# A change to a kernel

A Trainium2 kernel in raw Bass. Each change is traced through the code before it is run; then its result is given, and at the end why.

## The inputs

The reference program's inputs, by name, type and shape:

~~~text
x: float32 [2, 512, 128]
cond_1024: float32 [2, 128]
mask_BxS_bk0: bool [2, 512]
L0_cond_wi: float32 [128, 128]
L0_cond_ni: float32 [128]
L0_cond_wf: float32 [128, 128]
L0_cond_nf: float32 [128]
L0_cond_wg: float32 [128, 128]
L0_cond_ng: float32 [128]
L0_cond_wo: float32 [128, 128]
L0_cond_no_: float32 [128]
L0_cond_gn: float32 [128]
L0_cond_wm1: float32 [1024, 128]
L0_cond_nm1: float32 [128]
L0_cond_wm2: float32 [128, 512]
L0_cond_nm2: float32 [512]
L0_cond_wa0: float32 [128, 128]
L0_cond_na0: float32 [128]
L0_cond_wa1: float32 [1152, 128]
L0_cond_na1: float32 [128]
L0_cond_wa2: float32 [128, 576]
L0_cond_na2: float32 [576]
L0_cond_wa3: float32 [768, 128]
L0_cond_ba3: float32 [768]
L0_cond_na3: float32 [128]
L0_cond_wr: float32 [768]
L0_cond_wa4: float32 [768, 768]
L0_cond_ba4: float32 [768]
L0_cond_na4: float32 [768]
L1_cond_w_qkv: float32 [128, 384]
L1_cond_w_proj: float32 [128, 128]
L1_cond_b_proj: float32 [128]
L1_cond_w_fc1: float32 [128, 512]
L1_cond_b_fc1: float32 [512]
L1_cond_w_fc2: float32 [512, 128]
L1_cond_b_fc2: float32 [128]
L1_cond_w_ada: float32 [128, 768]
L1_cond_b_ada: float32 [768]
L2_cond_ada_w: float32 [128, 384]
L2_cond_ada_b: float32 [384]
L2_cond_ssm_w1: float32 [128, 128]
L2_cond_ssm_b1: float32 [128]
L2_cond_ssm_w2: float32 [128, 128]
L2_cond_ssm_b2: float32 [128]
L2_cond_bwd_w1: float32 [128, 128]
L2_cond_bwd_b1: float32 [128]
L2_cond_bwd_w2: float32 [128, 128]
L2_cond_bwd_b2: float32 [128]
L2_cond_ffada_w: float32 [128, 384]
L2_cond_ffada_b: float32 [384]
L2_cond_ff_w1: float32 [128, 256]
L2_cond_ff_b1: float32 [256]
L2_cond_ff_w2: float32 [256, 128]
L2_cond_ff_b2: float32 [128]
L3_cond_Wqkv: float32 [128, 384]
L3_cond_Wproj: float32 [128, 128]
L3_cond_bproj: float32 [128]
L3_cond_W1: float32 [128, 512]
L3_cond_b1: float32 [512]
L3_cond_W2: float32 [512, 128]
L3_cond_b2: float32 [128]
L3_cond_g1: float32 [128]
L3_cond_be1: float32 [128]
L3_cond_g2: float32 [128]
L3_cond_be2: float32 [128]
L3_cond_Wada: float32 [128, 768]
L3_cond_bada: float32 [768]
~~~

## The kernel

This version passes the check below. Parts that the changes do not touch are left out, as marked.

~~~python
import concourse.bass as bass
from concourse import mybir
from contextlib import ExitStack
F32, BF16, U8 = mybir.dt.float32, mybir.dt.bfloat16, mybir.dt.uint8
ACT = mybir.ActivationFunctionType
ALU = mybir.AluOpType
AX = mybir.AxisListType
B, S, D = 2, 512, 128
TB = S // 128
NH, HD = 16, D // 16
HG = 4
ADA = 576
# ... lines 13 to 17 left out
PIECES = (0, 0, 0, 1, 1, 2)
# ... lines 19 to 30 left out
ATT_W = {"ada": 0, "qkv": 768, "proj": 1152, "fc1": 1280, "fc2": 1792}
# ... lines 32 to 37 left out
def build(nc, x_in, out, wa_in, w0_in, w1_in, w2_in, w3_in, row0_in, rowa_in, rowg_in, col_in, mask_in, c_in, ident_in,
          cmask_in, inv_in, sel_in, fill_in):
    with ExitStack() as ctx:
# ... lines 41 to 43 left out
        def sem(name):
            if name not in sems:
                sems[name] = ctx.enter_context(nc.semaphore(name))
            return sems[name]
        x_tok = sb("x_tok", [128, B * TB, D])
        xn = sb("xn", [128, B * TB, D])
        hT = sb("hT", [128, B, S])
# ... lines 51 to 57 left out
        at = NWA + NW0
# ... lines 59 to 84 left out
        bank = [p[:, :] for p in PS]
        st6 = sb("st6", [128, 8, 6])
        mv = sb("mv", [128, 8, 2])
        rstd = sb("rstd", [128, 8])
# ... lines 89 to 93 left out
        cs = hT[0:2].rearrange("p b t -> p (b t)")[:, 0:OUT6]
# ... lines 95 to 114 left out
        WG0 = ((w1, ATT_W["proj"]), (w1, ATT_W["fc2"]), (w2, L2_W["w2"]), (w2, L2_W["f2"]), (w3, ATT_W["proj"]),
               (w3, ATT_W["fc2"]))
# ... lines 117 to 132 left out
        o_tok = xn[:, :, :].rearrange("p t (h e) -> p t h e", h=NH)
# ... lines 134 to 142 left out
        def tiles(b):
            return range(TB * b, TB * b + TB)
        def bt(b):
            return slice(TB * b, TB * b + TB)
        def wide(ap, n=TB):
            return ap.rearrange("p (o k) -> p o k", o=1).broadcast_to([128, n, ap.shape[1]])
        def per_token(ap, k=D):
            return ap.rearrange("p (t o) -> p t o", o=1).broadcast_to([128, ap.shape[1], k])
        def bank3(i):
            return bank[i].rearrange("p (t d) -> p t d", d=D)
        PARTS = ([(4, wa_f, WA_AT[4] + i * 1152, 1152, WA_AT[4] + i * 1152) for i in range(4)]
                 + [(5 + j, w0_f, W0_AT[j], W0_N[j], NWA + W0_AT[j]) for j in range(6)])
        LAYERS = {1: (w1, ATT_W), 2: (w2, L2_W), 3: (w3, ATT_W)}
        NORMS = [(1, 0, 1e-5), (1, 2, 1e-5), (2, 0, 1e-6), (2, 2, 1e-6), (3, 0, 1e-5), (3, 2, 1e-5)]
        MLPS = {1: dict(w=w1, at=ATT_W["fc1"], n=4, bias=COL["b1_1"], func=ACT.Gelu),
                2: dict(w=w2, at=L2_W["w1"], n=2, bias=COL["b1_2a"], func=ACT.Gelu),
                3: dict(w=w2, at=L2_W["f1"], n=2, bias=COL["b1_2f"], func=ACT.Gelu_apprx_tanh),
                5: dict(w=w3, at=ATT_W["fc1"], n=4, bias=COL["b1_3"], func=ACT.Gelu)}
        SEQ = ((0, "att", 1), (1, "mlp", 1), (2, "mlp", 2), (3, "mlp", 3), (4, "att", 3), (5, "mlp", 5))
        def max_steps(causal):
            steps = []
            for qt in range(TB):
                w = 128 * (qt + 1) if causal else S
                hb = max(1, 512 // w) if causal else 1
                hb = 2 if hb == 3 else min(hb, HG)
# ... lines 168 to 178 stand in the diff
        RING = (0, 1, 7)
        def schedule(n):
            maxima = [("max", u, i) for u in range(8) for i in range(n)]
            at, slots = 0, [[]]
# ... lines 183 to 201 stand in the diff
                    slots[-1].append(("out", s // 8 - 1))
                if s in EARLY:
                    slots[-1].append((EARLY[s], 0))
            slots.append([("out", 7), ("o_turn", 1), ("proj", 1), ("norm", 1)])
            return slots
        def ring_place(n_max, item):
            ring_items = [x for slot in schedule(n_max) for x in slot if x[0] not in OUTSIDE]
            return ring_items.index(item)
        @block.sync
        def _(sp):
            def load(dst, src, name):
                sp.dma_start(dst, src).then_inc(sem(name), 16)
            load(crow[:], c_in, "ld_cond")
            load(rowa, rowa_in, "ld_cond")
            load(col[:], col_in, "ld_col")
            load(inv[:], inv_in, "ld_const")
            load(sel[:], sel_in, "ld_const")
            load(ident[:], ident_in, "ld_const")
            load(cmask[:], cmask_in, "ld_const")
            load(wa_f[:, 0:WA_AT[4]], wa_in[:, 0:WA_AT[4]], "ld_wa")
            load(x_tok[:], x_in.rearrange("b (t p) d -> p (b t) d", p=128), "ld_x")
            load(wa_f[:, WA_AT[4]:NWA], wa_in[:, WA_AT[4]:NWA], "ld_wa4")
            load(w0_f, w0_in, "ld_w0")
            load(row0[:], row0_in.broadcast_to([128, ROW0_N]), "ld_row0")
            load(w1[:], w1_in, "ld_w123")
            load(rowg[:], rowg_in.broadcast_to([128, ROWG_N]), "ld_w123")
            load(w2[:], w2_in, "ld_w123")
            load(w3[:], w3_in, "ld_w123")
            load(maskb[:], mask_in, "ld_w123")
            sp.wait_ge(sem("tern"), len(PARTS))
            sp.wait_ge(sem("params_rows"), 1)
            q_and_k = NH * B * S
            for at in (0, q_and_k):
                load(big[KROWS:MROW, at:at + q_and_k], fill_in[0:1, :].broadcast_to([MROW - KROWS, NH * B * S]), "filled")
            load(big[MROW:MROW + 3, q_and_k:], fill_in[1:2, :].broadcast_to([3, NH * B * S]), "filled")
            for a, (layer, causal) in enumerate(((1, False), (3, True))):
                def stack(b, i0, i1):
                    for i in range(i0, i1):
                        qk, j = i // len(PIECES), i % len(PIECES)
                        if j == 0:
                            sp.wait_ge(sem(f"a{a}_split"), 2 * b + qk + 1)
                        dst, piece = ((QZ, PIECES[j]), (KZ, PIECES_K[j]))[qk]
                        sp.dma_start(dst[HD * j:HD * j + HD, :, b, :],
# ... lines 245 to 253 stand in the diff
            for b in range(B):
                sp.wait_ge(sem("x_done"), b + 1)
                sp.dma_start(out[b].rearrange("(t p) d -> p t d", p=128), x_tok[:, bt(b)]).then_inc(sem("stored"), 16)
            sp.wait_ge(sem("stored"), 16 * B)
        @block.gpsimd
        def _(pool):
            link = chained(pool, "pool_chain")
            def inv_root(dst, src, wait, count, done, n):
                pool.wait_ge(sem(wait), count)
                nc.gpsimd.tensor_tensor(dst, src, half[0:src.shape[0], 0:n], ALU.pow).then_inc(sem(done), 1)
            link(nc.gpsimd.memset(half[:], -0.5))
            nc.gpsimd.memset(ones[:], 1.0).then_inc(sem("ones"), 1)
            for k in range(6):
                if k in (2, 4):
                    b = k // 2 - 1
                    inv_root(rstd[:, bt(b)], var[:, bt(b)], "ln_a", b + 1, "ln_a_root", TB)
                inv_root(cst[:, 2:3], cst[:, 1:2], "c_ms", k + 1, "c_root", 1)
            def root(stage, b):
                inv_root(rstd[:, bt(b)], var[:, bt(b)], stage, b + 1, stage + "_root", TB)
            for b in range(B):
                root("ms_a", b)
            pool.wait_ge(sem("ld_w123"), 16 * 5)
            pool.wait_ge(sem("gates"), 3)
            for n, (w, at, k, layer, which) in enumerate((
                    (w1, ATT_W["proj"], 1, 0, 0), (w1, ATT_W["fc2"], 4, 0, 1), (w2, L2_W["w2"], 2, 1, 0),
                    (w2, L2_W["f2"], 2, 1, 1), (w3, ATT_W["proj"], 1, 2, 0), (w3, ATT_W["fc2"], 4, 2, 1))):
                if n == 2:
                    link(nc.gpsimd.tensor_tensor(rowg[:, 8 * D:9 * D], rowg[:, 8 * D:9 * D], rowg[:, 12 * D:13 * D], ALU.add))
                src = w[:, at:at + k * D].rearrange("p (c d) -> p c d", c=k)
                for b in (1, 0):
                    dst = wg1[:, WG1_AT[n]:WG1_AT[n] + k * D].rearrange("p (c d) -> p c d", c=k) if b else src
                    link(nc.gpsimd.tensor_tensor(dst, src, wide(gbc[:, layer, b, which], k), ALU.mult))
                    last = nc.gpsimd.tensor_tensor(gbc[:, layer, b, which], gbc[:, layer, b, which],
# ... lines 287 to 306 left out
            def add_bias(n, b):
                pool.wait_ge(sem("n_xn"), B * n + b + 1)
                if n == 2:
                    for t in tiles(b):
                        link(nc.gpsimd.tensor_scalar(junk[:, 0:D], gate_bias(n, b), maskf[:, t:t + 1], None, ALU.mult))
                        last = nc.gpsimd.tensor_tensor(x_tok[:, t], x_tok[:, t], junk[:, 0:D], ALU.add)
                        link(last)
                    pool.sem_inc(sem("n_bias"), 1)
                else:
                    nc.gpsimd.tensor_tensor(x_tok[:, bt(b)], x_tok[:, bt(b)], wide(gate_bias(n, b)),
                                            ALU.add).then_inc(sem("n_bias"), 1)
            def n_root(n, b):
                inv_root(rstd[:, bt(b)], var[:, bt(b)], "n_var", B * n + b + 1, "n_root", TB)
            for n, kind, layer in SEQ:
                for b in range(B):
                    if (n, b) in ((1, 0), (5, 0)):
                        continue
                    n_root(n, b)
                    if n != 2:
                        add_bias(n, b)
                    if n == 0 and b == 0:
                        pool.wait_ge(sem("hqT_ps"), B * TB)
                        link(nc.gpsimd.memset(scr[:, 4096:8192], 0.0))
                        for k in range(B):
                            nc.gpsimd.memset(V[k][:, :, :, 8:16], 1.0).then_inc(sem("v_ready"), 1)
                if kind == "att":
                    a = 0 if layer == 1 else 1
                    n_max = len(max_steps(layer == 3))
                    for u in range(8):
                        m = nm[:, u % 2]
                        pool.wait_ge(sem(f"a{a}_max"), n_max * (u + 1))
                        link(nc.gpsimd.tensor_copy(nm3[:, u % 2, 0], m))
                        link(nc.gpsimd.tensor_tensor(nmr[:], m, nm3[:, u % 2, 0], ALU.subtract))
                        link(nc.gpsimd.tensor_copy(nm3[:, u % 2, 1], nmr[:]))
# ... lines 341 to 349 stand in the diff
                        add_bias(n, b)
        @block.vector
        def _(dve):
            v = nc.vector
            link = chained(dve, "dve_chain")
            def ternary(j, w, at, n, to):
                for lo in range(0, n, 1152):
                    m = min(1152, n - lo)
                    src, dst = w[:, at + lo:at + lo + m], tern[:, to + lo:to + lo + m]
                    v.tensor_scalar(dst, src, wsc[:, j:j + 1], 0.5, ALU.mult, ALU.is_gt)
                    link(v.tensor_scalar(below[:, 0:m], src, wsc[:, j:j + 1], -0.5, ALU.mult, ALU.is_lt))
                    link(v.tensor_tensor(dst, dst, below[:, 0:m], ALU.subtract))
            def weight_scales(k, j0, j1):
                dve.wait_ge(sem("wtotal"), k)
                s = slice(j0, j1)
                link(v.tensor_copy(mean[:, s], bank[7][:, s]))
                if k == 2:
                    link(v.tensor_tensor(mean[:, 4:5], mean[:, 4:5], bank[7][:, 11:12], ALU.add))
                link(v.tensor_tensor(mean[:, s], mean[:, s], inv[:, s], ALU.mult))
                link(v.tensor_scalar(mean[:, s], mean[:, s], 1e-5, None, ALU.max))
                v.tensor_scalar(m127[:, s], mean[:, s], 1.0 / 127.0, None, ALU.mult)
                link(v.reciprocal(wsc[:, s], mean[:, s]))
            v.memset(magic[:, 0:1], MAGIC).then_inc(sem("magic"), 1)
            v.memset(magic[:, 1:2], -MAGIC).then_inc(sem("magic"), 1)
            dve.wait_ge(sem("ld_const"), 64)
# ... lines 375 to 397 left out
            def norm_stats(b, eps, done):
                for t in tiles(b):
                    last = v.bn_stats(st6[:, t], x_tok[:, t])
                link(last)
                for t in tiles(b):
                    last = v.bn_aggr(mv[:, t], st6[:, t])
                link(last)
                v.tensor_scalar(var[:, bt(b)], mv[:, bt(b), 1], eps, None, ALU.add).then_inc(sem(done), 1)
            def normed(b, wait, count):
                dve.wait_ge(sem(wait), count)
                for t in tiles(b):
                    last = v.tensor_scalar(xn[:, t], x_tok[:, t], mv[:, t, 0:1], rstd[:, t:t + 1],
                                           ALU.subtract, ALU.mult)
# ... lines 411 to 415 left out
            def stats_rows(src, n, eps, fill, k):
# ... lines 417 to 421 left out
            def bit_rows(src, n, name, j, fill):
# ... lines 423 to 425 left out
                link(v.tensor_tensor(cv[:, 0:n], src, row(name, n), ALU.mult))
                link(v.tensor_reduce(cst[:, 3:4], cv[:, 0:n], AX.X, ALU.max, apply_absolute_value=True))
                stats_rows(src, n, 1e-8, fill, k)
# ... lines 429 to 437 left out
                last = v.tensor_scalar(cqT[:, 0:2 * full], bank[0][:, 0:2 * full], MAGIC, None, ALU.subtract)
                if nch > full:
                    last = v.tensor_scalar(cqT[0:64, 2 * full:2 * nch], bank[0][0:64, 2 * full:2 * nch], MAGIC, None,
                                           ALU.subtract)
# ... lines 442 to 501 left out
            def modulated(b, wait, at, done):
# ... lines 503 to 508 left out
                link(v.tensor_tensor(mx[:, bt(b)], xn[:, bt(b)], wide(rows[:, at + D:at + 2 * D]), ALU.mult))
                v.tensor_tensor(mx[:, bt(b)], mx[:, bt(b)], wide(rows[:, at:at + D]), ALU.add).then_inc(sem(done), 1)
            def mean_square(b, wait, src, n, eps, done):
                dve.wait_ge(sem(wait), b + 1)
                v.tensor_scalar(var[:, bt(b)], src, 1.0 / n, eps, ALU.mult, ALU.add).then_inc(sem(done), 1)
# ... lines 514 to 527 left out
            def amax(b, m, src):
                return v.tensor_reduce(q4[:, 0, m, bt(b)], src, AX.X, ALU.max, apply_absolute_value=True)
            def ints(b, m, wait, count, bk, done):
                dve.wait_ge(sem(wait), count)
                v.tensor_scalar(qT[:, m, b], bank[bk], MAGIC, None, ALU.subtract).then_inc(sem(done), 1)
            def gated_add(b, m, wait, bk, at):
                if wait:
                    dve.wait_ge(sem(wait), b + 1)
                for i, t in enumerate(tiles(b)):
# ... lines 537 to 539 left out
                return v.tensor_tensor(x_tok[:, bt(b)], x_tok[:, bt(b)], mx[:, bt(b)], ALU.add)
# ... lines 541 to 545 left out
            def a_factors(b):
                dve.wait_ge(sem("ms_a_root"), b + 1)
                factors(b, slice(0, 3), slice(WI, WI + 3), rstd[:, bt(b)], "fac_a")
# ... lines 549 to 559 left out
            def scan(b):
                dve.wait_ge(sem("fT"), b + 1)
                v.tensor_tensor_scan(oT[:, b], hT[:, b], bank[4 * b], 0.0, ALU.mult, ALU.add).then_inc(sem("scan"), 1)
# ... lines 563 to 570 left out
            def u_mean_square(b):
                s = bt(b)
                dve.wait_ge(sem("ms_o_root"), b + 1)
                link(v.tensor_copy(rr[:, 1, s], rstd[:, s]))
# ... lines 575 to 578 left out
            def o_factors(b):
                s = bt(b)
                dve.wait_ge(sem("ms_u_root"), b + 1)
                link(v.tensor_tensor(rr[:, 1, s], rr[:, 1, s], rstd[:, s], ALU.mult))
# ... lines 583 to 586 left out
            def b_product(b):
                dve.wait_ge(sem("mx_b"), b + 1)
                link(v.tensor_tensor(xn[:, bt(b)], mx[:, bt(b)], wide(row0[:, ROW0["nm1"]:ROW0["nm1"] + D]), ALU.mult))
                link(amax(b, 0, xn[:, bt(b)]))
            def b_factors(b):
                dve.wait_ge(sem("ms_b_root"), b + 1)
                factors(b, 0, WM1, rstd[:, bt(b)], "fac_b")
# ... lines 594 to 601 left out
            def h_mean_square(b):
                s = bt(b)
                dq = q4[:, 4, 0, s]
                dve.wait_ge(sem("ss_h"), TB * (b + 1))
                link(v.tensor_tensor(ssq[:, 3, s], ssq[:, 3, s], dq, ALU.mult))
                link(v.tensor_tensor(ssq[:, 3, s], ssq[:, 3, s], dq, ALU.mult))
                v.tensor_scalar(var[:, s], ssq[:, 3, s], 1.0 / 512, 1e-8, ALU.mult, ALU.add).then_inc(sem("ms_h"), 1)
            def h_factors(b):
                s = bt(b)
                dve.wait_ge(sem("ms_h_root"), b + 1)
                link(v.tensor_tensor(rr[:, 2, s], q4[:, 4, 0, s], rstd[:, s], ALU.mult))
                factors(b, 1, WM2, rr[:, 2, s], "fac_h")
            def h_ints(t):
                dve.wait_ge(sem("hqT_ps"), t + 1)
                if t >= 2:
                    dve.wait_ge(sem("h_out"), t - 1)
                v.tensor_scalar(hqT[:, t % 2], bank[t % 2], MAGIC, None, ALU.subtract).then_inc(sem("hqT"), 1)
            def norm(n, b):
                norm_stats(b, NORMS[n][2], "n_var")
                n_normed(n, b)
            def h_residual(b):
                dve.wait_ge(sem("h_out"), TB * (b + 1))
                link(gated_add(b, 1, None, 6 + b, 5 * D))
                norm_stats(b, NORMS[0][2], "n_var")
            def n_normed(n, b):
# ... lines 627 to 632 stand in the diff
                dve.wait_ge(sem(f"a{a}_mid"), 2 * b + qk + 1)
                v.tensor_tensor(spl[:, qk, 2, b], resid[:, qk], spl[:, qk, 1, b], ALU.subtract).then_inc(sem(f"a{a}_split"), 1)
            def split_qk(a, b):
                less_high(a, b, 0)
                less_high(a, b, 1)
                low(a, b, 0)
                low(a, b, 1)
            def values(a, b):
                dve.wait_ge(sem(f"a{a}_v"), b + 1)
                if a == 0 and b == 0:
                    dve.wait_ge(sem("v_ready"), 2)
                v.tensor_copy(V[b][:, :, :, 0:8].rearrange("p t h e -> p (t h) e"),
                              bank[V_BANKS[b]].rearrange("p (t e) -> p t e", e=8)).then_inc(sem(f"a{a}_vs"), 1)
            for b in range(B):
                modulated(b, None, 0, "mx_a")
            for b in range(B):
                mean_square(b, "ss_a", ssq[:, 0, bt(b)], D, 1e-8, "ms_a")
            for m in range(3):
                a_product(0, m)
            a_factors(0)
            for m in range(3):
                a_product(1, m)
                a_ints(0, m)
            a_factors(1)
            a_dequantised(0)
# ... lines 658 to 702 left out
            h_ints(1)
            hidden_max(TB + 2)
            h_ints(2)
            hidden_max(TB + 3)
            h_mean_square(1)
            h_ints(3)
            h_factors(1)
            h_residual(0)
            h_ints(TB)
            h_ints(TB + 1)
            n_normed(0, 0)
            h_ints(TB + 2)
            h_ints(TB + 3)
            split_qk(0, 0)
            h_residual(1)
            n_normed(0, 1)
            for n, kind, layer in SEQ:
                if kind == "att":
                    a, causal = (0, False) if layer == 1 else (1, True)
                    if a == 1:
                        split_qk(a, 0)
                    values(a, 0)
                    steps = max_steps(causal)
                    ring = 0
# ... lines 727 to 732 stand in the diff
                            elif item == "k_high":
                                low(a, u, 0)
                                less_high(a, u, 1)
                            elif item == "low":
                                low(a, u, 1)
                                values(a, u)
# ... lines 739 to 745 stand in the diff
                            qt, hs, w = steps[step_[0]]
                            if u >= 2 and step_[0] == 0:
                                dve.wait_ge(sem(f"a{a}_nm3"), u - 1)
                            dst = nm[:, u % 2].rearrange("p (h t) -> p h t", t=TB)[:, hs[0]:hs[-1] + 1, qt]
                            v.tensor_reduce(dst, src[:, 0:w * len(hs)].rearrange("p (h w) -> p h w", w=w),
                                            AX.X, ALU.max, negate=True).then_inc(sem(f"a{a}_max"), 1)
                        elif item == "parts":
# ... lines 753 to 760 stand in the diff
                                            ALU.add).then_inc(sem(f"a{a}_x"), 1)
                            dve.wait_ge(sem(f"a{a}_x"), u + 1)
                            norm_stats(u, NORMS[n + 1][2], "n_var")
                        else:
                            b, g = u // 4, u % 4
                            src = src.rearrange("p (t h r) -> p t h r", t=TB, h=HG)
                            link(v.reciprocal(rec[:, u % 2], src[:, :, :, 8]))
                            v.tensor_tensor(o_tok[:, bt(b), HG * g:HG * g + HG, :], src[:, :, :, 0:8],
                                            rec[:, u % 2].rearrange("p t (h o) -> p t h o", o=1).broadcast_to([128, TB, HG, 8]),
                                            ALU.mult).then_inc(sem(f"a{a}_otok"), 1)
                else:
                    for b in range(B):
                        dve.wait_ge(sem("n_y"), B * MLP_NO[n] + b + 1)
                        dve.wait_ge(sem("n_bias"), B * n + b + 1)
                        if n == 2:
                            for i, t in enumerate(tiles(b)):
                                last = v.scalar_tensor_tensor(x_tok[:, t], bank[6 + b][:, i * D:(i + 1) * D],
                                                              maskf[:, t:t + 1], x_tok[:, t], ALU.mult, ALU.add)
                            link(last)
                        else:
                            link(v.tensor_tensor(x_tok[:, bt(b)], x_tok[:, bt(b)], bank3(6 + b), ALU.add))
                        if n == 5:
                            dve.sem_inc(sem("x_done"), 1)
                        else:
                            norm(n + 1, b)
        @block.scalar
        def _(act):
            s_ = nc.scalar
# ... lines 789 to 791 left out
            s_.activation(cs[:, 0:D], crow[:], ACT.Silu).then_inc(sem("silu_c"), 1)
            s_.activation(cT[:], col[:, COL["c"]:COL["c"] + 2], ACT.Silu).then_inc(sem("silu_c"), 1)
            def squares(count, n):
                act.wait_ge(sem("c_src"), count)
                s_.activation(junk[0:2, 0:n] if n <= 512 else jrow[:, 0:n], cs[:, 0:n], ACT.Square,
# ... lines 797 to 799 left out
            def magnitudes(j, src, to, n):
                return s_.activation(tern[:, to:to + n], src[:, 0:n], ACT.Abs, accum_out=absum[:, j:j + 1])
            def rounded(i):
                j, w, at, n, _ = PARTS[i]
                src = w[:, at:at + n]
                s_.activation(src, src, ACT.Identity, bias=magic[:, 0:1], scale=wsc[:, j:j + 1]).then_inc(sem("rounded"), 1)
            def ternaries(i0, i1):
                for i in range(i0, i1):
                    _, w, at, n, to = PARTS[i]
                    act.wait_ge(sem("clipped"), i + 1)
                    s_.activation(tern[:, to:to + n], w[:, at:at + n], ACT.Identity,
# ... lines 811 to 822 left out
            s_.activation(csg[:, 0:ADA], cs[:, 0:ADA], ACT.Silu).then_inc(sem("c_sig"), 1)
# ... lines 824 to 844 left out
            def table(func):
                s_.activation(warm[:], ones[:, 0:1], func)
            def row_squares(b, wait, src, k, done):
                act.wait_ge(sem(wait), b + 1)
                for i, t in enumerate(tiles(b)):
                    last = s_.activation(junk[:, i * D:(i + 1) * D], src(b, i, t), ACT.Square, accum_out=ssq[:, k, t:t + 1])
                last.then_inc(sem(done), 1)
                act.wait_ge(sem(done), b + 1)
            def quantise(b, wait, count, src, m, dst, done):
                act.wait_ge(sem(wait), count)
                for t in tiles(b):
                    last = s_.activation(dst[:, t], src[:, t], ACT.Identity, bias=magic[:, 0:1], scale=q4[:, 3, m, t:t + 1])
                last.then_inc(sem(done), 1)
            for b in range(B):
                act.wait_ge(sem("pbc_rest"), b + 1)
                s_.copy(pbc[:, b, 2 * D:], bank[4 * b]).then_inc(sem("pbc_copied"), 1)
# ... lines 861 to 866 left out
            for b in range(B):
                s = bt(b)
                act.wait_ge(sem("yd_a"), b + 1)
                s_.activation(sg[0][:, s], vq[0][:, s], ACT.Sigmoid)
                s_.activation(sg[1][:, s], vq[1][:, s], ACT.Sigmoid, scale=-1.0).then_inc(sem("sig_a"), 1)
                s_.activation(mx[:, s], vq[1][:, s], ACT.Sigmoid).then_inc(sem("f"), 1)
                s_.activation(sg[2][:, s], vq[2][:, s], ACT.Sigmoid).then_inc(sem("sig_g"), 1)
                act.wait_ge(sem("ifT"), b + 1)
                s_.copy(hT[:, b], bank[4 * b + 1]).then_inc(sem("fT"), 1)
# ... lines 876 to 883 left out
            for b in range(B):
                quantise(b, "fac_b", b + 1, xn, 0, xn, "qm_b")
            def gate(t):
                act.wait_ge(sem("h_ps"), t + 1)
                s_.activation(hv[:, t], bank[2 + 2 * (t % 2)], ACT.Silu, scale=q4[:, 4, 0, t:t + 1]).then_inc(sem("h_sig"), 1)
            def hidden_squares(t):
# ... lines 890 to 892 left out
                s_.activation(junk[:, 0:512], hu[:, t], ACT.Square, accum_out=ssq[:, 3, t:t + 1]).then_inc(sem("ss_h"), 1)
            def quantised_hidden(t):
                act.wait_ge(sem("fac_h"), t // TB + 1)
                s_.activation(hv[:, t], hv[:, t], ACT.Identity, bias=magic[:, 0:1],
# ... lines 897 to 903 left out
            hidden_squares(B * TB - 1)
            for t in range(TB - 1, B * TB):
                quantised_hidden(t)
            def modulate(n, b, src, name, count):
                l, k, _ = NORMS[n]
                act.wait_ge(sem(name), count)
                if n == 0:
                    act.wait_ge(sem("gates"), 3)
                s_.activation(hT[:, b], src, ACT.Identity, bias=modc[:, l - 1, k, b:b + 1],
                              scale=modc[:, l - 1, k + 1, b:b + 1]).then_inc(sem("n_hT"), 1)
            for n, kind, layer in SEQ:
                if kind == "att":
                    a, causal = (0, False) if layer == 1 else (1, True)
                    for b in range(B):
                        modulate(n, b, bank[TURN_BANK], "n_T", TURNS.index((n, b)) + 1)
                        for qk in range(2):
                            i = 2 * b + qk
                            act.wait_ge(sem(f"a{a}_qk"), i + 1)
                            s_.copy(spl[:, qk, 0, b], bank[QK_BANKS[i]]).then_inc(sem(f"a{a}_hi"), 1)
                        for qk in range(2):
                            i = 2 * b + qk
                            act.wait_ge(sem(f"a{a}_r"), i + 1)
                            s_.copy(spl[:, qk, 1, b], resid[:, qk]).then_inc(sem(f"a{a}_mid"), 1)
                    def unit_out(u):
                        act.wait_ge(sem(f"a{a}_pv"), TB * (u + 1))
# ... lines 929 to 934 stand in the diff
                        for kt in range(TB):
                            q0 = 128 * kt if causal else 0
# ... lines 937 to 942 stand in the diff
                                e += 1
                                act.wait_ge(sem(f"a{a}_sc"), e)
                                if TB * u + kt >= 2:
                                    act.wait_ge(sem(f"a{a}_pv"), TB * u + kt - 1)
                                s_.activation(P[:, kt % 2, 2 * p:2 * p + 2, q0:S], E[(e - 1) % 2][:, :, q0:S], ACT.Exp,
# ... lines 948 to 953 stand in the diff
                        if (n, b) in TURNS:
                            modulate(n, b, bank[b], "n_T", TURNS.index((n, b)) + 1)
                        for c in range(m["n"]):
                            i = m["n"] * b + c
                            act.wait_ge(sem(f"n{n}_h"), i + 1)
                            s_.activation(hid[:, b, c], bank[2 + i % 4], m["func"],
                                          bias=col[:, m["bias"] + c:m["bias"] + c + 1]).then_inc(sem(f"n{n}_hid"), 1)
                    if n + 1 in MLPS and MLPS[n + 1]["func"] != m["func"]:
                        table(MLPS[n + 1]["func"])
        @block.tensor
        def _(pe):
            t_ = nc.tensor
            pe.wait_ge(sem("ld_const"), 64)
            pe.wait_ge(sem("ones"), 1)
            pe.wait_ge(sem("absum"), 1)
            t_.matmul(bank[7][:, 0:4], ones[:], absum[:, 0:4], start=True, stop=True).then_inc(sem("wtotal"), 1)
            def rows_product(k, n, wj, outs):
                nch = (n + 127) // 128
                pe.wait_ge(sem("c_q"), k)
                for c in range(nch):
                    m = min(128, n - 128 * c)
                    last = t_.transpose(bank[0][0:m, 2 * c:2 * c + 2], cq[:, 128 * c:128 * c + m], ident[0:2, 0:2])
                last.then_inc(sem("c_qT"), 1)
                pe.wait_ge(sem("c_qTs"), k)
                width = WA_N[wj] // nch if wj != 2 else D
# ... lines 979 to 1009 left out
            def turn(bk, src, b, done=None):
                for i, t in enumerate(tiles(b)):
                    last = t_.transpose(bank[bk][:, i * D:(i + 1) * D], src[:, t], ident[:])
# ... lines 1013 to 1021 left out
            for b in range(B):
                pe.wait_ge(sem("pbc_copied"), b + 1)
                for m in range(2):
                    pe.wait_ge(sem("qm_a"), 3 * b + m + 1)
                    turn(4 * b + 2 * m, vq[m], b, "qm_aT")
                pe.wait_ge(sem("qm_a"), 3 * b + 3)
                pe.wait_ge(sem("qT_a"), 3 * b + 1)
                turn(4 * b, vq[2], b, "qm_aT")
# ... lines 1030 to 1033 left out
            for b in range(B):
                pe.wait_ge(sem("iv"), b + 1)
                pe.wait_ge(sem("f"), b + 1)
                turn(4 * b, vq[0], b)
                turn(4 * b + 1, mx, b, "ifT")
# ... lines 1039 to 1042 left out
            for b in range(B):
                pe.wait_ge(sem("qm_o"), b + 1)
                turn(4 * b, vq[1], b, "qm_oT")
# ... lines 1046 to 1067 left out
                pe.wait_ge(sem("hqT"), t + 1)
                for c in range(4):
                    last = t_.matmul(bank[6 + b][:, i * D:(i + 1) * D], hqT[:, t % 2, c * D:(c + 1) * D],
                                     tern[:, at + c * D:at + (c + 1) * D], start=(c == 0), stop=(c == 3))
                last.then_inc(sem("h_out"), 1)
            pe.wait_ge(sem("qm_b"), 1)
            turn(2, xn, 0, "qm_bT")
            hidden_product(0)
            hidden_product(1)
            pe.wait_ge(sem("qm_b"), 2)
            turn(6, xn, 1, "qm_bT")
            for t in range(2, B * TB - 1):
                hidden_product(t)
            turned_hidden(0)
            hidden_product(B * TB - 1)
            def attention_turn(n, b):
                pe.wait_ge(sem("n_xn"), B * n + b + 1)
                turn(TURN_BANK, xn, b, "n_T")
            def attention_products(n, b):
                layer = SEQ[n][2]
                a = 0 if layer == 1 else 1
                w, at = LAYERS[layer][0], ATT_W["qkv"]
                pe.wait_ge(sem("n_hT"), B * n + b + 1)
                for qk in range(2):
                    if b == 1 and qk == 1:
# ... lines 1093 to 1098 stand in the diff
                    last = t_.matmul(bank[V_BANKS[b]][:, i * D:(i + 1) * D], hT[:, b, i * D:(i + 1) * D],
                                     w[:, at + 2 * D:at + 3 * D], start=True, stop=True)
                last.then_inc(sem(f"a{a}_v"), 1)
            for t in range(1, B * TB - 1):
                turned_hidden(t)
                hidden_out(t - 1)
            turned_hidden(B * TB - 1)
            attention_turn(0, 0)
# ... lines 1107 to 1112 stand in the diff
                if i >= 4:
                    pe.wait_ge(sem(f"n{n}_hid"), i - 3)
                t_.matmul(bank[2 + i % 4], m["w"][:, m["at"] + c * D:m["at"] + (c + 1) * D], hT[:, b],
                          start=True, stop=True).then_inc(sem(f"n{n}_h"), 1)
            for n, kind, layer in SEQ:
                if kind == "att":
                    a, causal = (0, False) if layer == 1 else (1, True)
# ... lines 1120 to 1125 stand in the diff
                    kinds = []
                    def consumed(r):
                        if kinds[r] == "n_turn":
                            pe.wait_ge(sem("n_hT"), B * (n + 1) + 1)
                            return
                        name = {"max": "max", "parts": "nmp", "out": "otok", "o_turn": "oTs", "proj": "x"}[kinds[r]]
# ... lines 1132 to 1141 stand in the diff
                        kinds.append(item)
                        if r >= len(RING):
                            consumed(r - len(RING))
                        dst = bank[RING[r % len(RING)]]
                        if item == "parts":
                            pe.wait_ge(sem(f"a{a}_nm3"), u + 1)
                            last = t_.transpose(dst.bitcast(BF16)[0:48, 0:128], nm3[:, u % 2].rearrange("p i k -> p (i k)"),
                                                cmask[:, 0])
                        elif item == "out":
                            pe.wait_ge(sem(f"a{a}_pvs"), u + 1)
                            for k in range(TB):
                                last = t_.transpose(dst[:, k * D:(k + 1) * D], oT[:, u % 2, k * D:(k + 1) * D], ident[:])
                        elif item in ("o_turn", "n_turn"):
                            if item == "o_turn":
                                pe.wait_ge(sem(f"a{a}_otok"), 4 * (u + 1))
                            else:
                                pe.wait_ge(sem("n_xn"), B * (n + 1) + u + 1)
                            for k, t in enumerate(tiles(u)):
                                last = t_.transpose(dst[:, k * D:(k + 1) * D], xn[:, t], ident[:])
                        elif item == "proj":
                            pe.wait_ge(sem(f"a{a}_oTs"), u + 1)
                            pe.wait_ge(sem("wg"), 6)
                            for k in range(TB):
                                last = t_.matmul(dst[:, k * D:(k + 1) * D], hT[:, u, k * D:(k + 1) * D],
                                                 gated_w(n, u, 0), start=True, stop=True)
                        else:
                            qt, hs, wd = steps[i]
                            if u == 4 and i == 0:
                                pe.wait_ge(sem(f"a{a}_split"), 4)
                                pe.wait_ge(sem(f"a{a}_stack1"), 16 * 2 * len(PIECES))
                            for k, h in enumerate(hs):
                                o = dst[:, k * wd:(k + 1) * wd]
                                last = t_.matmul(o, QZ[0:MROW, HG * g + h, b, qt * 128:(qt + 1) * 128],
                                                 KZ[0:MROW, HG * g + h, b, 0:wd], start=True, stop=not causal)
                                if causal:
                                    last = t_.matmul(o[:, wd - 128:wd], cmask[:, 0], cmask[:, 1], start=False, stop=True)
                        last.then_inc(sem(f"a{a}_ring"), 1)
                    def probs_out(u, kt):
                        b, g = u // 4, u % 4
                        q0 = 128 * kt if causal else 0
# ... lines 1182 to 1192 left out
                    for x in slots[0]:
                        ring_item(*x)
                    pe.wait_ge(sem(f"a{a}_split"), 4)
                    pe.wait_ge(sem(f"a{a}_vs"), 2)
                    for s in range(64):
                        u, kt, p = s // 8, s // 2 % 4, s % 2
                        b, g = u // 4, u % 4
                        q0 = 128 * kt if causal else 0
# ... lines 1201 to 1204 left out
                        for j in range(2):
                            h = HG * g + 2 * p + j
                            o = E[s % 2][:, j, q0:S]
                            last = t_.matmul(o, KZ[0:MROW + 3, h, b, kt * 128:(kt + 1) * 128],
                                             QZ[0:MROW + 3, h, b, q0:S], start=True, stop=not causal)
                            if causal:
                                last = t_.matmul(o[:, 0:128], cmask[:, 0], cmask[:, 2], start=False, stop=True)
                        last.then_inc(sem(f"a{a}_sc"), 1)
                        for x in slots[s + 1]:
# ... lines 1214 to 1218 left out
                    for c in range(4):
                        ring_item(*slots[65][c])
                        mlp_in(n + 1, 0, c)
                else:
                    m = MLPS[n]
                    for b in range(B):
                        if (n, b) in TURNS and b == 0:
                            pe.wait_ge(sem("n_xn"), B * n + 1)
                            turn(0, xn, 0, "n_T")
# ... lines 1228 to 1231 left out
                        if b == 0:
                            pe.wait_ge(sem("n_xn"), B * n + 2)
                            turn(1, xn, 1, "n_T")
# ... lines 1235 to 1240 left out
def kernel(**inputs):
# ... lines 1242 to 1254 left out
    def by_feature(w):
        qk = w[:, :2 * D].reshape(D, 2, NH, HD).transpose(0, 1, 3, 2).reshape(D, 2 * D)
        return np.concatenate([qk, w[:, 2 * D:]], 1)
# ... lines 1258 to 1276 left out
    cmask = np.stack([np.eye(128), np.where(i[None] > i[:, None], NEG, 0.0), np.where(i[:, None] > i[None], NEG, 0.0)], 1)
# ... lines 1278 to 1280 left out
    arrays = {
        "x": g["x"], "wa": wa, "w0": w0, "w1": w1, "w2": w2, "w3": w3, "row0": row0,
        "rowa": np.repeat(rowa, 2, 0), "rowg": rowg,
        "col": np.stack(cols, 1), "mask": g["mask_BxS_bk0"].reshape(B * TB, 128).T, "c": g["cond_1024"],
        "ident": np.eye(128, dtype=np.float32), "cmask": cmask.astype(ml_dtypes.bfloat16),
        "inv": np.tile(np.array([1.0 / k for k in numel], np.float32), (128, 1)), "sel": sel,
        "fill": np.stack([np.zeros(NH * B * S), np.ones(NH * B * S)]).astype(ml_dtypes.bfloat16),
# ... lines 1288 to 1297 left out
~~~

## The check

Each version is built for the chip and then run in the instruction-level simulator with its race detector on. The run must end, and the outputs must be finite and agree with the reference within bounds. A version can fail by a data race, a semaphore race, a deadlock, NaN or inf, wrong values, a read of memory that it has not written, or a refusal by the build. The simulator fills memory that was never written with NaN and refuses most reads of bytes that still belong to an earlier tile.

## Change 1, to the kernel above

~~~diff
--- before.py
+++ after.py
@@ -168,11 +168,11 @@
                 for h in range(0, HG, hb):
                     steps.append((qt, list(range(h, min(h + hb, HG))), w))
             return steps
-        START = {3: "turn", 6: "qkv", 9: "q_high", 10: "k_high", 11: "low"}
-        OUTSIDE = ("turn", "qkv", "q_high", "k_high", "low", "norm")
+        START = {16: {2: ("v",), 3: ("q_high",), 5: ("k_high",), 6: ("low",)}, 11: {0: ("v", "q_high", "k_high", "low")}}
+        OUTSIDE = ("v", "q_high", "k_high", "low", "norm")
         LAG = 2
-        EARLY = {38: "o_turn", 40: "proj", 42: "norm", 44: "n_turn"}
-        MODULATED = 46
+        EARLY = {54: "o_turn", 56: "proj", 62: "n_turn"}
+        COPIED, MODULATED = 56, 64
         TURNS = [(n, b) for n, _, _ in SEQ for b in range(B) if b or n not in (1, 5)]
         MLP_NO = {n: i for i, n in enumerate(MLPS)}
         TURN_BANK, QK_BANKS, V_BANKS = 4, (2, 3, 6, 2), (5, 3)
@@ -183,19 +183,18 @@
             def advance(to):
                 nonlocal at
                 while at < min(to, len(maxima)):
-                    if at in START:
-                        slots[-1].append((START[at], 1))
+                    slots[-1] += [(item, 1) for item in START[n].get(at, ())]
                     slots[-1].append(maxima[at])
                     at += 1
                     if at > n and at % n == LAG:
                         slots[-1].append(("parts", at // n - 1))
             ahead = n + n // 2
-            first = n + 4
+            first = 2 * n
             advance(min(first, ahead))
-            last = 8 * (len(maxima) - ahead) // n
+            last = 8 * (len(maxima) - ahead + 0) // n
             for s in range(64):
                 slots.append([])
-                advance(min(ahead + ((s + 1) * n + 7) // 8, first + (s + 1) * n // 5))
+                advance(min(ahead + ((s + 1) * n + 7) // 8 - (0 if s >= 39 else 0), first + (s + 1) * n // 5))
                 if s == last + 1:
                     slots[-1].append(("parts", 7))
                 if s >= 8 and s % 8 == 5:
@@ -245,9 +244,8 @@
                                      spl[:, qk, piece, b, :]).then_inc(sem(f"a{a}_stack{b}"), 16)
                 n_dma = 2 * len(PIECES)
                 stack(0, 0, n_dma)
+                stack(1, 0, n_dma)
                 for u in range(2 * TB):
-                    if 1 <= u <= 3:
-                        stack(1, (u - 1) * n_dma // 3, u * n_dma // 3)
                     b, g = u // 4, u % 4
                     sp.wait_ge(sem(f"a{a}_nmp"), u + 1)
                     sp.dma_start(QZ[MROW:MROW + 3, HG * g:HG * g + HG, b, :], nmp[:, u % 2]).then_inc(sem(f"a{a}_mrow{u % 2}"), 16)
@@ -341,9 +339,13 @@
                         nc.gpsimd.tensor_tensor(nm3[:, u % 2, 2], nmr[:], nm3[:, u % 2, 1],
                                                 ALU.subtract).then_inc(sem(f"a{a}_nm3"), 1)
                         pool.wait_ge(sem(f"a{a}_nm3"), u + 1)
-                        if u == 5:
+                        if u == 6:
                             n_root(n + 1, 0)
-                        elif u == 6:
+                            pool.wait_ge(sem("n_root"), B * (n + 1) + 1)
+                            for t in tiles(0):
+                                last = nc.gpsimd.tensor_scalar(xn[:, t], x_tok[:, t], mv[:, t, 0:1], rstd[:, t:t + 1],
+                                                               ALU.subtract, ALU.mult)
+                            last.then_inc(sem("n_xn"), 1)
                             add_bias(n + 1, 0)
                 if n == 2:
                     for b in range(B):
@@ -627,6 +629,8 @@
                 normed(b, "n_root", B * n + b + 1).then_inc(sem("n_xn"), 1)
             def less_high(a, b, qk):
                 k = 2 * b + qk
+                if b:
+                    dve.wait_ge(sem(f"a{a}_split"), qk + 1)
                 dve.wait_ge(sem(f"a{a}_hi"), k + 1)
                 v.tensor_tensor(resid[:, qk], bank[QK_BANKS[k]], spl[:, qk, 0, b], ALU.subtract).then_inc(sem(f"a{a}_r"), 1)
             def low(a, b, qk):
@@ -727,6 +731,7 @@
                     for item, u, *step_ in (x for slot in schedule(len(steps)) for x in slot):
                         if item in OUTSIDE:
                             if item == "norm":
+                                dve.wait_ge(sem("n_xn"), B * (n + 1) + 1)
                                 n_normed(n + 1, u)
                             elif item == "q_high":
                                 less_high(a, u, 0)
@@ -739,7 +744,7 @@
                             continue
                         src = bank[RING[ring % len(RING)]]
                         ring += 1
-                        if item == "n_turn":
+                        if item in ("o_turn", "n_turn"):
                             continue
                         dve.wait_ge(sem(f"a{a}_ring"), ring)
                         if item == "max":
@@ -753,8 +758,6 @@
                             if u >= 2:
                                 dve.wait_ge(sem(f"a{a}_mrow{u % 2}"), 16 * (u // 2))
                             v.tensor_copy(nmp[:, u % 2], src.bitcast(BF16)[0:48, 0:128]).then_inc(sem(f"a{a}_nmp"), 1)
-                        elif item == "o_turn":
-                            v.tensor_copy(hT[:, u], src).then_inc(sem(f"a{a}_oTs"), 1)
                         elif item == "proj":
                             dve.wait_ge(sem("n_bias"), B * n + u + 1)
                             v.tensor_tensor(x_tok[:, bt(u)], x_tok[:, bt(u)], src.rearrange("p (t d) -> p t d", d=D),
@@ -929,6 +932,10 @@
                         if u >= 2:
                             act.wait_ge(sem(f"a{a}_otok"), u - 1)
                         s_.copy(oT[:, u % 2], bank[6]).then_inc(sem(f"a{a}_pvs"), 1)
+                    def turned_output(b):
+                        r = ring_place(len(max_steps(causal)), ("o_turn", b))
+                        act.wait_ge(sem(f"a{a}_ring"), r + 1)
+                        s_.copy(hT[:, b], bank[RING[r % len(RING)]]).then_inc(sem(f"a{a}_oTs"), 1)
                     e = 0
                     table(ACT.Exp)
                     for u in range(8):
@@ -937,6 +944,8 @@
                             for p in range(2):
                                 if kt == 1 and p == 1 and u >= 1:
                                     unit_out(u - 1)
+                                if e == COPIED:
+                                    turned_output(0)
                                 if e == MODULATED:
                                     r = ring_place(len(max_steps(causal)), ("n_turn", 0))
                                     modulate(n + 1, 0, bank[RING[r % len(RING)]], f"a{a}_ring", r + 1)
@@ -948,6 +957,7 @@
                                               scale=SCALE).then_inc(sem(f"a{a}_p"), 1)
                     table(MLPS[n + 1]["func"])
                     unit_out(7)
+                    turned_output(1)
                 else:
                     m = MLPS[n]
                     for b in range(B):
@@ -1093,6 +1103,10 @@
                         pe.wait_ge(sem(f"a{a}_split"), 1)
                     t_.matmul(bank[QK_BANKS[2 * b + qk]], w[:, at + qk * D:at + (qk + 1) * D], hT[:, b],
                               start=True, stop=True).then_inc(sem(f"a{a}_qk"), 1)
+            def attention_values(n, b):
+                layer = SEQ[n][2]
+                a = 0 if layer == 1 else 1
+                w, at = LAYERS[layer][0], ATT_W["qkv"]
                 if b == 1:
                     pe.wait_ge(sem(f"a{a}_split"), 2)
                 for i in range(TB):
@@ -1107,6 +1121,7 @@
             hidden_out(B * TB - 2)
             hidden_out(B * TB - 1)
             attention_products(0, 0)
+            attention_values(0, 0)
             def mlp_in(n, b, c):
                 m = MLPS[n]
                 i = m["n"] * b + c
@@ -1120,6 +1135,9 @@
                     if n != 0:
                         attention_turn(n, 0)
                         attention_products(n, 0)
+                        attention_values(n, 0)
+                    attention_turn(n, 1)
+                    attention_products(n, 1)
                     steps = max_steps(causal)
                     ring = 0
                     slots = schedule(len(steps))
@@ -1132,10 +1150,8 @@
                         pe.wait_ge(sem(f"a{a}_{name}"), kinds[:r + 1].count(kinds[r]))
                     def ring_item(item, u, i=0):
                         if item in OUTSIDE:
-                            if item == "turn":
-                                attention_turn(n, u)
-                            elif item == "qkv":
-                                attention_products(n, u)
+                            if item == "v":
+                                attention_values(n, u)
                             return
                         b, g = u // 4, u % 4
                         r = len(kinds)
~~~

### Trace

1. The hunks, in order.
   - Schedule constants: `START` becomes a table per step count, `OUTSIDE` now lists "v", and `EARLY` becomes {54 o_turn, 56 proj, 62 n_turn}. "norm" for b=0 is gone. `COPIED, MODULATED = 56, 64`.
   - `schedule`: `first = 2 * n`; two other edits add or subtract 0.
   - SP: `stack(1, 0, n_dma)` moves ahead of the u loop (a{a}_split, a{a}_stack1).
   - Pool: the u==5 root moves to u==6, with a wait on n_root, a normalise of xn tiles 0–3, an n_xn increment and `add_bias`.
   - DVE: `less_high` waits for split when b is 1; "norm" waits for n_xn; the o_turn copy is removed.
   - ACT: `turned_output` copies the o_turn bank to hT and increments oTs.
   - PE: `attention_values` is split out of the products; turn and products for b=1 move before the ring.

2. Step counts and list positions. Without the causal mask w=512 and hb=1, so 4 × 4 = 16 steps. With it, widths 128, 256, 384, 512 give 1+2+4+4 = 11. Both keys of `START` exist, so the lookup succeeds. For n=16 there are 128 maxima, ahead = 24, first = 32, and `advance(min(32, 24))` puts 24 maxima in slot 0, "v" before number 2 and "low" before number 6.

3. Does the early b=1 work overwrite banks? `attention_turn(n, 1)` rewrites bank 4 after `attention_products(n, 0)`, which waited for n_hT B*n+1, and ACT raises that when it has read bank 4. Products for b=1 use bank 6, and bank 2 behind `pe.wait_ge(sem(f"a{a}_split"), 1)`. Bank 6 was last read by `h_residual(0)` on DVE, ahead of the n_xn that PE waited for. Values for b=1 use bank 3 after split 2. Closed for the banks printed.

4. Can resid be overwritten early? `less_high(a, 1, qk)` waits for split qk+1, raised by `low(a, 0, qk)`, which itself waited for the mid copy by ACT. Both readers of resid[:, qk] are finished. Closed by the new wait.

5. Does the first stretch move? For a=0, DVE runs `split_qk(0, 0)`, `h_residual(1)`, `n_normed(0, 1)`. PE has issued products for b=0 and all `hidden_out` calls before waiting for n_xn 2. ACT copies hi 1–2 and mid 1–2, then modulates b=1. DVE takes max 0–2, then q_high (hi 3), max 3–4, k_high (mid 3), max 5, low (mid 4). ACT supplies each from products already issued. SP waits for split 3 and 4 before the first mrow DMA; no max of u=0 depends on that DMA. No cycle here.

6. When does Pool reach u=7? At u=6 it finishes nm3[6], waits for nm3 ≥ 7, then calls `n_root(n + 1, 0)`. For n=0 this is `inv_root(..., "n_var", B * n + b + 1, ...)` with n=1, b=0: a wait for n_var ≥ 3. Pool issues nothing for u=7 until that is met.

7. Who raises n_var to 3? The first two increments come from `h_residual(0)` and `h_residual(1)`. The third is `norm_stats(u, NORMS[n + 1][2], "n_var")` in the DVE "proj" branch, for u=0. That branch needs the ring increment of PE's ("proj", 0). `EARLY` puts ("proj", 0) at s=56, and the only other proj is ("proj", 1) at the end.

8. Where does PE need nm3[7]? The parts item executes `pe.wait_ge(sem(f"a{a}_nm3"), u + 1)`, so ("parts", 7) needs nm3 ≥ 8. `advance` adds parts only when at % 16 == 2 and at > 16: at = 18 gives parts 0, at = 114 gives parts 6. Parts 7 comes from `if s == last + 1`, with last = 8 * (128 - 24 + 0) // 16 = 52, thus s=53.

9. Together: PE works through its slots in program order, and s=53 precedes s=56. At s=53 PE waits for nm3 ≥ 8. Pool raises the eighth only in u=7, behind its wait for n_var 3. That needs ("proj", 0), which PE would issue three slots later. Is there another increment of nm3 or n_var? nm3 is raised once per u by the subtraction in the Pool loop. DVE meets its own items in the same schedule order, so its parts 7 also precedes proj 0. This is a cycle on every timing.

10. Was the old constant consistent with this reading? There the root was at u==5, so it held back nm3[6], needed by parts 6. Position 114 comes from 24 + (16(s+1)+7)//8 ≥ 114, s=44, while proj stood at 40. Proj came first, so the reading agrees with the passing version. The new one moved the root by one unit but proj by 16 slots, past parts 7.

11. The causal case does not rescue it, since a=0 is run first. For completeness: n=11, ahead=16, last = 8*(88-16)//11 = 52, so parts 7 is also at s=53, before proj at 56.

12. Does `MODULATED = 64` fire? ACT sets `e = 0`, tests `if e == MODULATED` and afterwards executes `e += 1`, over 8 × 4 × 2 = 64 trips. The tested values are 0 to 63, so 64 never matches. The printed lines after the loop are `table`, `unit_out(7)` and `turned_output(1)`, with no modulate. The MLP branch skips (1, 0), which is absent from `TURNS`.

13. What follows from that? The n_hT count stays at 2. In slot 65, out 7, o_turn 1 and proj 1 are the first, second and third ring items after n_turn. Proj 1 calls `consumed` on n_turn and waits for n_hT ≥ 3. ACT cannot reach modulate(1, 1), because it needs the `n1_h` counts of `mlp_in` for c=2 and 3, which PE issues after proj 1. This is a second cycle, reached only if the first were absent.

14. Remaining places. n_xn now has increments from two engines, but Pool's n_xn 3 comes after n_var 3 and DVE's fourth waits for 3, so they are ordered. Pool's new operands xn, x_tok, mv and rstd are SBUF and written earlier; GpSimd touches no PSUM. ACT may read the ring bank in PSUM and write hT in SBUF, and it waits for ring r+1 first.

15. Forecast. The cycle of steps 6 to 9 is met first, in the first attention block around s=53, on every schedule: PE waits for Pool, Pool for DVE, DVE for PE. Step 13 would be a second hang later. No race in the printed lines precedes them. The run is expected to stop with engines waiting on each other.

Verdict before the run: it deadlocks (chance of passing: 2 in 100).

### Result

The version deadlocked.

~~~text
DeadlockException: Deadlock detected!
simulate(): machine quiescent with 17 timeline(s) still parked — deadlock:
  core 0 I-117: parked on SemWait { wait: SyncWait { sync_type: semaphore, id: 115, ant_name: Some("a0_nmp"), wait_mode: sem_ge_imm, wait_value: Some(8), wait_reg: None }, receive_overhead_ns: 0 }
  core 0 I-1493: parked on SemWait { wait: SyncWait { sync_type: semaphore, id: 212, ant_name: Some("a0_ring"), wait_mode: sem_ge_imm, wait_value: Some(141), wait_reg: None }, receive_overhead_ns: 11 }
  core 0 I-2419: parked on SemWait { wait: SyncWait { sync_type: semaphore, id: 237, ant_name: Some("a0_sc"), wait_mode: sem_ge_imm, wait_value: Some(55), wait_reg: None }, receive_overhead_ns: 4 }
  core 0 I-353: parked on SemWait { wait: SyncWait { sync_type: semaphore, id: 150, ant_name: Some("n_var"), wait_mode: sem_ge_imm, wait_value: Some(3), wait_reg: None }, receive_overhead_ns: 35 }
[cut]
~~~

## Trying a fix

Step 9 found this cycle: Pool I-353 waits for n_var 3, DVE I-1493 for a0_ring 141, PE for nm3 ≥ 8; SP I-117 waits behind it for a0_nmp 8. The repair must raise the eighth a0_nm3 before Pool waits; here it also makes step 13's `MODULATED` match within 0 to 63. The message is cut.

~~~diff
--- before.py
+++ after.py
@@ -173,5 +173,5 @@
         LAG = 2
         EARLY = {54: "o_turn", 56: "proj", 62: "n_turn"}
-        COPIED, MODULATED = 56, 64
+        COPIED, MODULATED = 56, 63
         TURNS = [(n, b) for n, _, _ in SEQ for b in range(B) if b or n not in (1, 5)]
         MLP_NO = {n: i for i, n in enumerate(MLPS)}
@@ -340,5 +340,5 @@
                                                 ALU.subtract).then_inc(sem(f"a{a}_nm3"), 1)
                         pool.wait_ge(sem(f"a{a}_nm3"), u + 1)
-                        if u == 6:
+                        if u == 7:
                             n_root(n + 1, 0)
                             pool.wait_ge(sem("n_root"), B * (n + 1) + 1)
~~~

Pool now raises nm3 8 before it waits for n_var 3, so parts 7 passes and PE reaches proj 0. At `e == 63` ACT modulates after the turn that PE issues behind score 62. The first `mlp_in` follows out 7, whose wait for pvs 8 lies behind that modulate in ACT's order. The left-out waits around `probs_out` and a race in Pool's new normalise, hidden by the deadlock, are the remaining risks. Chance of passing: 83 in 100.

The patched version passed the check.

The run confirms that the two lines together end the hang, with no race or wrong value reported; neither was run alone, so the hang of step 13 was never seen, and the patched version was not run on a chip. It cures the fault and keeps the change's slots, with ("proj", 0) still after ("parts", 7) in the schedule. The try's "must" is too strong about a0_nm3: moving `EARLY`'s o_turn and proj ahead of parts 7 is another place to mend (not run). `COPIED` would have to move with them, since proj 0 waits for the a0_oTs that ACT raises at `e == COPIED`.

## Why change 1 failed

The deciding rule comes from the code: no engine's wait may need, even through other engines, what that engine issues behind it. Before the change, proj at 40 stood ahead of the parts that Pool's wait held back. The second rule concerns a one-shot test on a counter: its constant must be a value that the loop tests, as 46 was. A chip would hang too; the Trainium skill's page on debugging hangs names unsatisfiable semaphore waits as a cause.

The trace in hindsight. Step 9, built on 6 to 8, decided it, and the waits reported fit it: PE's own wait is not in the printed part of the message, but parts 7 is the 141st ring item, the one that DVE waits for. Its positions hold on a recount: parts 7 at s=53 for 16 and for 11 steps, proj at 56, parts 6 at s=44 in the old schedule. Step 13's second hang was not reached; the patched version removes its ground, since 63 is the last value tested. Step 3 closed only for the banks printed; the patched version keeps that early order and shows no conflict in the simulator.

To carry over. When a blocking wait sits in one engine's unit loop and either it or another engine's schedule positions move, compute the slot of the item that needs the loop's next output and the slot of the item that satisfies the wait; where one engine issues both in order, the second must come first.
